# A change to a kernel

A Trainium2 kernel in raw Bass. Each change is traced through the code before it is run; then its result is given, and at the end why.

## The inputs

The reference program's inputs, by name, type and shape:

~~~text
x: float32 [12500, 256]
src: int32 [200000]
dst: int32 [200000]
L0_gnn_W: float32 [256, 512]
L0_gnn_b: float32 [256]
L0_ffn_router_w: float32 [8, 256]
L0_ffn_w1: float32 [8, 256, 256]
L0_ffn_b1: float32 [8, 256]
L0_ffn_w2: float32 [8, 256, 256]
L0_ffn_b2: float32 [8, 256]
~~~

## The kernel

This version passes the check below. Parts that the changes do not touch are left out, as marked.

~~~python
import concourse.bass as bass
from concourse import mybir
from concourse.alu_op_type import AluOpType as ALU
from contextlib import ExitStack
P = 128
N = 12500
D = 256
E = 8
EDGES = 200000
T = (N + P - 1) // P
TAIL = N - (T - 1) * P
NP = T * P
CH = 125
NCH = EDGES // CH
GC = 32
NG = NCH // GC
BITS = 7
EXP0 = 16
POW0 = 4 * 6
GA = 6
H1, H2 = 4, 25
TP = H1 * H2
assert TP >= T
KEY = 16384
B = 7
NB = T // B
XT = 256
RB = 14
R = 1 << RB
assert R >= NP + XT
NT = (2 * NP + E * (XT - 1)) // XT + 1
DUMMY = NT - 2 * NP // XT
ROWS = E * R + DUMMY * XT
SCALE = 64.0
EPS = 1e-5
class Count:
    def __init__(self, eng, sem):
        self.eng, self.sem, self.base, self.n = eng, sem, 0, 0
    def start(self, base):
        self.base, self.n = base, 0
    def done(self, instruction):
        instruction.then_inc(self.sem, 1)
        self.n += 1
    def settle(self):
        self.eng.wait_ge(self.sem, self.base + self.n)
def gnn_moe(nc, x, src_cols, edge_rows, wg, bg, rw, w1, b1, w2, b2, out):
    f32, f16, bf16, i32, u16, u8 = (mybir.dt.float32, mybir.dt.float16, mybir.dt.bfloat16, mybir.dt.int32, mybir.dt.uint16,
                               mybir.dt.uint8)
    ACT = mybir.ActivationFunctionType
    AX = mybir.AxisListType
    ds = bass.ds
    SIZE = {f32: 4, i32: 4, f16: 2, bf16: 2, u16: 2}
    agg_rows = nc.dram_tensor("agg_rows", [NP + P, D], f32).ap()
    tok_rows = nc.dram_tensor("tok_rows", [ROWS, 2 * D], f16).ap()
    y_rows = nc.dram_tensor("y_rows", [NT * XT, D], f32).ap()
    ctx = ExitStack()
    with ctx:
        def sb(name, shape, dt):
            return ctx.enter_context(nc.sbuf_tensor(name, shape, dt))
        def sem(name):
            return ctx.enter_context(nc.semaphore(name))
        xs = sb("xs", [P, T, D], f32)
# ... lines 63 to 65 left out
        rws = sb("rws", [P, 2, E], f32)
        b1s = sb("b1s", [P, E, 2], f32)
# ... lines 68 to 71 left out
        rstd = sb("rstd", [P, T], f32)
        nmr = sb("nmr", [P, T], f32)
# ... lines 74 to 83 left out
        comb = sb("comb", [P, 2, T], f32)
# ... lines 85 to 87 left out
        pow2 = sb("pow2", [P, NG], i32)
# ... lines 89 to 106 left out
        arena = sb("arena", [P, arena_bytes], u8)
        class Arena:
            def __init__(self):
                self.at = 0
            def take(self, shape, dt):
                n = SIZE[dt]
                for s in shape[1:]:
                    n *= s
                a = arena[0:shape[0], self.at:self.at + n].bitcast(dt)
                self.at += (n + 31) // 32 * 32
                assert self.at <= arena_bytes, self.at
                names = "abcd"[:len(shape) - 1]
                if len(names) > 1:
                    a = a.rearrange(f"p ({' '.join(names)}) -> p {' '.join(names)}",
                                    **{k: s for k, s in zip(names, shape[1:])})
                return a
# ... lines 123 to 136 left out
        vbuf = one.take([P, NG, T], u16)
# ... lines 138 to 160 left out
        t32 = three.take([P, B, D], f32)
# ... lines 162 to 181 left out
        which = four.take([P, 2 * T], i32)
# ... lines 183 to 187 left out
        bank = [ctx.enter_context(nc.psum_tensor(f"bank{i}", [P, 512], f32)) for i in range(8)]
        s_src, s_small, s_wg = sem("s_src"), sem("s_small"), sem("s_wg")
# ... lines 190 to 192 left out
        zeroed, iota_ready, consts_ready = sem("zeroed"), sem("iota_ready"), sem("consts_ready")
        pool_done, vec_done = sem("pool_done"), sem("vec_done")
        passed, turn = sem("passed"), sem("turn")
        std_ready, ln_ready, var_ready = sem("std_ready"), sem("ln_ready"), sem("var_ready")
        onehots_ready, onehots_used, last_ready, last_taken = (sem("onehots_ready"), sem("onehots_used"),
                                                               sem("last_ready"), sem("last_taken"))
# ... lines 199 to 204 left out
        cid_ready, scaled, x32_ready = sem("cid_ready"), sem("scaled"), sem("x32_ready")
# ... lines 206 to 209 left out
        pg_full = [sem("pg_full0"), sem("pg_full1")]
        pg_used = sem("pg_used")
# ... lines 212 to 226 left out
        out_ready, s_out = sem("out_ready"), sem("s_out")
        block = ctx.enter_context(nc.Block())
        x_chunk = T // len(s_x)
        def tokens(a, t, n):
            return a[ds(t * P, n * P), :].rearrange("(s p) d -> p s d", p=P)
        @block.sync
        def _(sp):
            sp.dma_start(srcs, src_cols).then_inc(s_src, 16)
            sp.dma_start(bgs[:, :], bg.rearrange("(a d) -> a d", a=1).broadcast_to([P, D])).then_inc(s_small, 16)
            sp.dma_start(wgf, wg).then_inc(s_wg, 16)
            for c in range(len(s_x)):
                n = x_chunk if c < len(s_x) - 1 else x_chunk - 1
                sp.dma_start(xs[:, c * x_chunk:c * x_chunk + n, :], tokens(x, c * x_chunk, n)).then_inc(s_x[c], 16)
            sp.wait_ge(zeroed, 1)
            sp.dma_start(xs[0:TAIL, T - 1, :], x[(T - 1) * P:N, :]).then_inc(s_x[-1], 16)
            sp.dma_start(rws[:, :, :].rearrange("p a e -> p (a e)"), rw).then_inc(s_small, 16)
            sp.dma_start(b1s[:, :, :].rearrange("p a e -> p (a e)"), b1).then_inc(s_small, 16)
            sp.wait_ge(s_small, 48)
            sp.dma_start(agg_rows[NP:NP + P, :], bgs[:, :]).then_inc(s_brow, 16)
            sp.wait_ge(zt_ready, 1)
            for j in range(DUMMY):
                sp.dma_start(tok_rows[E * R + j * XT:E * R + (j + 1) * XT, :].rearrange("(h p) d -> p h d", p=P),
                             zt[:, :, :]).then_inc(dummies_stored, 16)
            sp.wait_ge(brow_zeroed, 1)
            sp.wait_ge(bparts_ready, 1)
            for n in range(3):
                sp.dma_start(brow[n:n + 1, :], bpart[:, n, :]).then_inc(s_brows, 16)
            def load_weight(w, e, c):
                sp.dma_start(wst[:, c, :], w[ds(e, 1), c * P:(c + 1) * P, :].rearrange("e k f -> k (e f)")
                             ).then_inc(s_wst[c], 16)
            def store_agg(i):
                for k in range(2):
                    sp.wait_ge(agg_copied, 2 * i + k + 1)
                    sp.dma_start(agg_rows[ds((2 * i + k) * P, P), :], pb[:, k, :]).then_inc(agg_stored[k], 16)
            def store_and_load(i, c, w, e):
                store_agg(i)
                sp.wait_ge(w_prep, i + 1)
                load_weight(w, e, c)
# ... lines 265 to 281 left out
            for k in range(2):
                sp.wait_ge(scattered[k], 16 * 2 * B * (NB // 2))
            for e in range(E):
                row = sp.value_load(zrow[0:1, e:e + 1], min_val=0, max_val=E * R - XT)
# ... lines 286 to 289 left out
            def load_tile(j, k):
                row = sp.value_load(tab[0:1, 1, ds(j, 1)], min_val=0, max_val=ROWS - XT)
                sp.dma_start(xd[:, k, :, :],
                             tok_rows[ds(row, XT), :].rearrange("(h p) d -> p h d", p=P)).then_inc(xd_full[k], 16)
            def store_tile(j, k):
                sp.wait_ge(y_taken, j + 1)
                sp.dma_start(y_rows[ds(j * XT, XT), :].rearrange("(h p) d -> p h d", p=P),
                             yb[:, k, :, :]).then_inc(y_stored[k], 16)
# ... lines 298 to 312 left out
            with sp.Fori(0, NB - 1) as b:
                sp.wait_ge(out_ready, b + 1)
                sp.dma_start(tokens(out, b * B, B), xs[:, ds(b * B, B), :]).then_inc(s_out, 16)
            sp.wait_ge(out_ready, NB)
            sp.dma_start(tokens(out, (NB - 1) * B, B - 1), xs[:, (NB - 1) * B:T - 1, :]).then_inc(s_out, 16)
            sp.dma_start(out[(T - 1) * P:N, :], xs[0:TAIL, T - 1, :]).then_inc(s_out, 16)
            sp.wait_ge(s_out, 16 * (NB + 1))
        @block.gpsimd
        def _(pool):
            did = Count(pool, pool_done)
            gp = nc.gpsimd
            gp.iota(iota, [[1, P], [0, 2]], 0, 0, allow_small_or_imprecise_dtypes=True).then_inc(iota_ready, 1)
            gp.memset(brow, 0.0).then_inc(brow_zeroed, 1)
            for j in range(GC):
                gp.memset(weigh[:, j // 2, :, j % 2], 2.0 ** (BITS * j + EXP0 - 127)).then_inc(iota_ready, 1)
            gp.memset(zt[:, :, :], 0.0).then_inc(zt_ready, 1)
            gp.memset(onesh, 1.0).then_inc(consts_ready, 1)
            did.done(gp.iota(pow2[:, :].bitcast(f32), [[1, NG]], POW0 // 4, 0, allow_small_or_imprecise_dtypes=True))
            gp.memset(xs[:, T - 1, :], 0.0).then_inc(zeroed, 1)
            gp.memset(one8[:, :], 1.0).then_inc(consts_ready, 1)
            gp.memset(zcol[:, :], 0.0).then_inc(consts_ready, 1)
            gp.memset(eps[:, :], EPS).then_inc(iota_ready, 1)
            gp.iota(nid[:, :], [[P, T]], 0, 1, allow_small_or_imprecise_dtypes=True).then_inc(consts_ready, 1)
            did.done(gp.memset(ident[:, :], 0.0))
            did.done(gp.memset(identh[:, :], 0.0))
            did.settle()
            gp.tensor_scalar(pow2[:, :], pow2[:, :].bitcast(f32), float(4 << 23), None, ALU.mult).then_inc(consts_ready, 1)
            for m in (ident, identh):
                gp.affine_select(out=m[:, :], in_=m[:, :], compare_op=ALU.not_equal, fill=1.0, base=0,
                                 pattern=[[-1, P]], channel_multiplier=1).then_inc(consts_ready, 1)
            def prepare_weight(ws, e, m, c, base):
                did.start(base)
                pool.wait_ge(s_wst[c], 16 * m + 16)
                pool.sem_inc(turn, 1)
                did.done(gp.tensor_scalar(wst[:, c, :], wst[:, c, :], SCALE, None, ALU.mult))
                did.settle()
                high, low = (ws[:, n, ds(e, 1), c, :].rearrange("p e f -> p (e f)") for n in range(2))
                did.done(gp.tensor_copy(high, wst[:, c, :]))
                did.settle()
                gp.tensor_tensor(low, wst[:, c, :], high, ALU.subtract).then_inc(w_prep, 1)
            def low_tokens(i, first):
                for k in range(2):
                    pool.wait_ge(x32_ready, 2 * i + k + 1)
                    if not first:
                        pool.wait_ge(g_ready, 2 * i + k - 1)
                    gp.tensor_tensor(xl[:, k, :], x32[:, k, :], xh[:, k, :], ALU.subtract).then_inc(xl_ready, 1)
            def add_self(i):
                for k in range(2):
                    pool.wait_ge(self_copied, 2 * i + k + 1)
                    xt_ = xs[:, ds(2 * i + k, 1), :].rearrange("p a d -> p (a d)")
                    gp.tensor_tensor(xt_, xt_, sf[:, k, :], ALU.add).then_inc(self_added, 1)
            gp.iota(kcode, [[KEY, CH]], KEY, 0, allow_small_or_imprecise_dtypes=True).then_inc(consts3_ready, 1)
            did.done(gp.memset(tri, 1.0))
# ... lines 366 to 371 left out
            gp.affine_select(out=tri, in_=tri, compare_op=ALU.is_gt, fill=0.0, base=0,
                             pattern=[[1, P]], channel_multiplier=-1).then_inc(consts3_ready, 1)
            pool.wait_ge(s_small, 48)
            low_tokens(0, True)
            before_w = did.n
# ... lines 377 to 388 left out
            def gather_edges(b, k):
                pool.wait_ge(cid_ready, b + 2)
                pool.sem_inc(turn, 1)
                for s in range(B):
                    gp.indirect_dma_start(er[:, k, s, :], None, edge_rows,
                                          bass.IndirectOffsetOnAxis(cst[:, k, s:s + 1], 0)).then_inc(er_full[k], 16)
# ... lines 395 to 400 left out
            pool.wait_ge(s_brow, 16)
            def gather_agg(b, k):
                pool.wait_ge(pidx_ready, b + 1)
                pool.sem_inc(turn, 1)
                for s in range(B):
                    gp.indirect_dma_start(pg[:, k, s, :], None, agg_rows,
                                          bass.IndirectOffsetOnAxis(pidx[:, k, s:s + 1], 0)).then_inc(pg_full[k], 16)
            def scatter_tokens(b, k):
                pool.wait_ge(sidx_ready, b + 1)
                pool.sem_inc(turn, 1)
                for s in range(B):
                    for r in range(2):
                        gp.indirect_dma_start(tok_rows, bass.IndirectOffsetOnAxis(sidx[:, k, r, s:s + 1], 0),
                                              thl[:, k, s, :], None).then_inc(scattered[k], 16)
            gather_agg(0, 0)
            with pool.Fori(0, NB // 2 - 1) as i:
                gather_agg(2 * i + 1, 1)
                scatter_tokens(2 * i, 0)
                gather_agg(2 * i + 2, 0)
                scatter_tokens(2 * i + 1, 1)
            gather_agg(NB - 1, 1)
            scatter_tokens(NB - 2, 0)
            scatter_tokens(NB - 1, 1)
            pool.wait_ge(experts_done, 1)
            def gather_results(b, k):
                pool.wait_ge(yidx_ready, b + 1)
                pool.sem_inc(turn, 1)
                for s in range(B):
                    for r in range(2):
                        gp.indirect_dma_start(yg[:, k, r, s, :], None, y_rows,
                                              bass.IndirectOffsetOnAxis(yidx[:, k, r, s:s + 1], 0)
                                              ).then_inc(yg_full[k], 16)
            with pool.Fori(0, NB // 2) as i:
                for k in range(2):
                    gather_results(2 * i + k, k)
        @block.scalar
        def _(act):
            sc = nc.scalar
            act.wait_ge(var_ready, 1)
            act.wait_ge(iota_ready, 2 + GC)
            sc.activation(rstd[:, :], mv[:, :, 1], ACT.Sqrt, bias=eps[:, :]).then_inc(std_ready, 1)
            act.wait_ge(ln_ready, 1)
            act.wait_ge(s_brows, 48)
            def normalise(i):
                for k in range(2):
                    t = 2 * i + k
                    sc.activation(xn[:, k, :], xs[:, ds(t, 1), :].rearrange("p a d -> p (a d)"), ACT.Identity,
                                  bias=nmr[:, ds(t, 1)], scale=rstd[:, ds(t, 1)]).then_inc(xn_ready, 1)
            def take_transposed(i, first):
                for k in range(2):
                    act.wait_ge(xt_ready, 2 * i + k + 1)
                    sc.activation(xh[:, k, :], bank[k][:, 0:D], ACT.Copy).then_inc(xh_ready, 1)
                    if not first:
                        act.wait_ge(xl_ready, 2 * i + k - 1)
                    sc.activation(x32[:, k, :], bank[k][:, 0:D], ACT.Copy).then_inc(x32_ready, 1)
            def take_products(i, k, first):
                act.wait_ge(g_ready, 2 * i + k + 1)
                if not first:
                    act.wait_ge(agg_stored[k], 16 * i)
                sc.activation(pb[:, k, :], bank[5 + k][:, 0:D], ACT.Copy, scale=1.0 / SCALE).then_inc(agg_copied, 1)
                if not first:
                    act.wait_ge(self_added, 2 * i + k - 1)
                sc.activation(sf[:, k, :], bank[2 + k][:, 0:D], ACT.Copy, scale=1.0 / SCALE).then_inc(self_copied, 1)
            def scale_group(g):
                act.wait_ge(last_taken, g + 1)
                v = vbuf[:, ds(g, 1), :].rearrange("p a t -> p (a t)")
                sc.activation(v.bitcast(bf16), v, ACT.Copy, scale=pow2[:, ds(g, 1)].bitcast(f32)).then_inc(scaled, 1)
            def pair_step(i, first, ahead):
                take_products(i, 0, first)
                if ahead:
                    act.wait_ge(xt_ready, 2 * i + 4)
                    normalise(i + 2)
                take_products(i, 1, first)
                take_transposed(i + 1, False)
                scale_group(i)
            normalise(0)
            take_transposed(0, True)
            normalise(1)
            pair_step(0, True, True)
            with act.Fori(1, T // 2 - 2) as i:
                pair_step(i, False, True)
            pair_step(T // 2 - 2, False, False)
            take_products(T // 2 - 1, 0, False)
            take_products(T // 2 - 1, 1, False)
            for g in range(T // 2 - 1, NG):
                scale_group(g)
            def token_batch(b, k):
                act.wait_ge(var_ready, b + 2)
                sc.activation(rstd[:, ds(b * B, B)], mv[:, ds(b * B, B), 1], ACT.Sqrt,
                              bias=eps[:, :]).then_inc(std_ready, 1)
                act.wait_ge(ln_ready, b + 2)
                for s in range(B):
                    t = b * B + s
                    sc.activation(t32[:, s, :], xs[:, ds(t, 1), :].rearrange("p a d -> p (a d)"), ACT.Identity,
                                  bias=nmr[:, ds(t, 1)], scale=rstd[:, ds(t, 1)]).then_inc(t_ready, 1)
                for s in range(B):
                    act.wait_ge(tt_ready, b * B + s + 1)
                    sc.activation(tT[:, s % 2, :], bank[s % 2][:, 0:D], ACT.Copy).then_inc(ttc_ready, 1)
                act.wait_ge(ldiff_ready, b + 1)
                sc.activation(lex, lg, ACT.Exp).then_inc(lexp_ready, 1)
            with act.Fori(0, NB // 2) as i:
                for k in range(2):
                    token_batch(2 * i + k, k)
            act.wait_ge(tab_ready, 1)
            def take_tokens(j, k, first):
                act.wait_ge(xt4_ready, j + 1)
                if not first:
                    act.wait_ge(h_ready, j - 1)
                sc.activation(xT[:, k, 0, :, :].rearrange("p a b -> p (a b)"),
                              bank[k][:, :].bitcast(f16)[:, 0:2 * XT], ACT.Copy).then_inc(xt4_hi, 1)
            def hidden(j, k, first):
                e = act.value_load(tab[0:1, 0, ds(j, 1)], min_val=0, max_val=E - 1)
                act.wait_ge(h_ready, j + 1)
                if not first:
                    act.wait_ge(hl_ready, j - 1)
                for c in range(2):
                    last = sc.activation(h32[:, k, c, :], bank[2 + k][:, c * XT:(c + 1) * XT], ACT.Gelu,
                                         bias=b1s[:, ds(e, 1), c], scale=1.0 / SCALE)
                last.then_inc(gelu_ready, 1)
            def step_of_two(i, first):
                for k in range(2):
                    take_tokens(2 * i + k + 2, k, False)
                    hidden(2 * i + k + 1, 1 - k, first and k == 0)
# ... lines 524 to 531 left out
        def _(pe):
            mm = nc.tensor.matmul
            pe.wait_ge(consts_ready, 7)
            def group_of_chunks(g, k, first):
                pe.wait_ge(onehots_ready, g + 1)
                if not first:
                    pe.wait_ge(last_taken, g)
                for c in range(GC):
                    last = mm(bank[4][:, 0:TP], oh_lo[:, k, c // 2, :, c % 2], oh_hi[:, c // 2, :, c % 2],
                              start=(c == 0), stop=(c == GC - 1))
                last.then_inc(onehots_used, 1)
            def node_linear(i, k, first):
                pe.wait_ge(xh_ready, 2 * i + k + 1)
                pe.wait_ge(xl_ready, 2 * i + k + 1)
                if not first:
                    pe.wait_ge(self_copied, 2 * i + k - 1)
                    pe.wait_ge(agg_copied, 2 * i + k - 1)
                n = 0
                for c in range(2):
                    for a, w in ((xh, 0), (xh, 1), (xl, 0)):
                        for to, half in ((bank[2 + k], 0), (bank[5 + k], 1)):
                            mm(to[:, 0:D], a[:, k, c * P:(c + 1) * P], wgs[:, w, c, half * D:(half + 1) * D],
                               start=(n == 0), stop=(n == 5 and half == 0))
                        n += 1
                mm(bank[5 + k][:, 0:D], onesh, brow, start=False, stop=True).then_inc(g_ready, 1)
            def node_transposes(i, first):
                for k in range(2):
                    pe.wait_ge(xn_ready, 2 * i + k + 1)
                    if not first:
                        pe.wait_ge(x32_ready, 2 * i + k - 1)
                    for c in range(2):
                        last = nc.tensor.transpose(bank[k][:, c * P:(c + 1) * P], xn[:, k, c * P:(c + 1) * P],
                                                   ident[:, :])
                    last.then_inc(xt_ready, 1)
            def pair_step(i, first):
                node_transposes(i + 1, False)
                node_linear(i, 0, first)
                node_linear(i, 1, first)
# ... lines 570 to 572 left out
            node_transposes(0, True)
            pair_step(0, True)
            group_of_chunks(GA, 0, False)
            pair_step(1, False)
            group_of_chunks(GA + 1, 1, False)
            with pe.Fori(1, (NG - GA) // 2) as i:
                for u in range(2):
                    pair_step(2 * i + u, False)
                    group_of_chunks(2 * i + GA + u, u, False)
            with pe.Fori(NG - GA, T // 2 - 1) as i:
                pair_step(i, False)
            node_linear(T // 2 - 1, 0, False)
            node_linear(T // 2 - 1, 1, False)
            pe.wait_ge(consts3_ready, 7)
            def token_batch(b, k, first):
                for s in range(B + 1):
                    if s < B:
                        pe.wait_ge(t_ready, b * B + s + 1)
                        if not (first and s < 2):
                            pe.wait_ge(ttc_ready, b * B + s - 1)
                        for c in range(2):
                            last = nc.tensor.transpose(bank[s % 2][:, c * P:(c + 1) * P],
                                                       t32[:, s, c * P:(c + 1) * P], ident[:, :])
                        last.then_inc(tt_ready, 1)
                    if s >= 1:
                        q = s - 1
                        pe.wait_ge(ttc_ready, b * B + q + 1)
                        for c in range(2):
                            last = mm(bank[2][:, q * E:(q + 1) * E], tT[:, q % 2, c * P:(c + 1) * P], rws[:, c, :],
                                      start=(c == 0), stop=(c == 1))
                last.then_inc(lg_ready, 1)
                pe.wait_ge(msk_ready, b + 1)
                places = bank[3][:, 0:(B + 1) * E]
                mm(places, tri, msk.rearrange("p a e -> p (a e)"), start=True, stop=False)
                for s in range(B):
                    n = B - s
                    last = mm(bank[3][:, (s + 1) * E:(B + 1) * E].rearrange("p (a e) -> p a e", e=E), ones,
                              msk[:, s:s + 1, :].broadcast_to([P, n, E]), start=False, stop=(s == B - 1))
                last.then_inc(pos_ready, 1)
            token_batch(0, 0, True)
            token_batch(1, 1, False)
            with pe.Fori(1, NB // 2) as i:
                for k in range(2):
                    token_batch(2 * i + k, k, False)
            pe.wait_ge(tab_ready, 1)
            pe.wait_ge(w_prep, 4 * E)
            def tile_in(i, k, j, first):
                pe.wait_ge(xd_full[k], 16 * i + 16)
                if not first:
                    pe.wait_ge(xt4_hi, j - 1)
                    pe.wait_ge(xt4_lo, j - 1)
                for w in range(2):
                    flip = bank[k + 6 * w][:, :].bitcast(f16)
                    for c in range(2):
                        for h in range(2):
                            at = c * XT + h * P
                            last = nc.tensor.transpose(flip[:, at:at + P],
                                                       xd[:, k, h, w * D + c * P:w * D + (c + 1) * P], identh[:, :])
                last.then_inc(xt4_ready, 1)
            def expert_of(j):
                return pe.value_load(tab[0:1, 0, ds(j, 1)], min_val=0, max_val=E - 1)
# ... lines 634 to 661 left out
            def step_of_two(i, first):
                e = [expert_of(2 * i), expert_of(2 * i + 1), expert_of(2 * i + 2)]
                for k in range(2):
                    j = 2 * i + k
                    tile_in(i + 1, k, j + 2, False)
                    tile_hidden(j + 1, 1 - k, e[k + 1], first and k == 0)
                    tile_out(j, k, e[k], first)
# ... lines 669 to 679 left out
        def _(dve):
            ve = nc.vector
            did = Count(dve, vec_done)
            def step(instruction):
                did.done(instruction)
                did.settle()
# ... lines 686 to 692 left out
            did.done(ve.scalar_tensor_tensor(hi2, part, -float(H2), srcs, ALU.mult, ALU.add))
            dve.wait_ge(s_small, 48)
            step(ve.tensor_scalar(brest, bgs[0:1, :], SCALE, None, ALU.mult))
            for n in range(3):
# ... lines 697 to 708 left out
            def layer_statistics(b):
                for s in range(B):
                    did.done(ve.bn_stats(bst3[:, s, :], xs[:, ds(b * B + s, 1), :].rearrange("p a d -> p (a d)")))
                did.settle()
                dve.sem_inc(passed, 1)
                for s in range(B):
                    did.done(ve.bn_aggr(mvb[:, s, :], bst3[:, s, :]))
                did.settle()
                did.done(ve.tensor_copy(mv[:, ds(b * B, B), :], mvb[:, :, :]))
            dve.wait_ge(iota_ready, 2 + GC)
            dve.wait_ge(consts_ready, 7)
            def pairs(table, g):
                return table[:, ds(g * GC, GC)].rearrange("p (c q) -> p c q", q=2).unsqueeze(2)
            def low_onehots(g, k, first):
                if not first:
                    dve.wait_ge(onehots_used, g - 1)
                ve.tensor_tensor(oh_lo[:, k, :, :, :], iota[0:CH, :, :].unsqueeze(1).broadcast_to([CH, GC // 2, P, 2]),
                                 pairs(lo7, g).broadcast_to([CH, GC // 2, P, 2]), ALU.is_equal)
# ... lines 727 to 742 left out
            def take_group(g):
                dve.wait_ge(onehots_used, g + 1)
                sums = bank[4][:, 0:T].bitcast(u16).rearrange("p (t h) -> p t h", h=2)
                ve.tensor_scalar(vbuf[:, ds(g, 1), :].rearrange("p a t -> p (a t)"), sums[:, :, 1], 7, None,
                                  ALU.logical_shift_right).then_inc(last_taken, 1)
            def group(g, k, first, base):
                did.start(base)
                low_onehots(g, k, isinstance(g, int) and g < 2)
                if not first:
                    take_group(g - 1)
                high_onehots(g, first)
            per = 2 * B + 1
            for c in range(len(s_x)):
                if c < GA:
                    group(c, c % 2, c == 0, before)
                    before += 3
                dve.wait_ge(s_x[c], 16 if c < len(s_x) - 1 else 32)
                for k in range(2):
                    did.start(before)
                    layer_statistics(2 * c + k)
                    before += per
            did.settle()
            dve.sem_inc(var_ready, 1)
            dve.wait_ge(std_ready, 1)
            did.done(ve.reciprocal(rstd[:, :], rstd[:, :]))
            did.settle()
            ve.scalar_tensor_tensor(nmr[:, :], mv[:, :, 0], -1.0, rstd[:, :], ALU.mult, ALU.mult).then_inc(ln_ready, 1)
            before += 1
            with dve.Fori(GA // 2, NG // 2) as i:
                for k in range(2):
                    group(2 * i + k, k, False, before + 3 * (2 * i + k - GA))
            did.start(before + 3 * (NG - GA))
            take_group(NG - 1)
            dve.wait_ge(scaled, NG)
            step(ve.tensor_reduce(rstd[:, :], vbuf.bitcast(bf16).rearrange("p g t -> p t g"), AX.X, ALU.max))
            group_of, field = gat, slots[:, 0, :]
            bits = rstd[:, :].bitcast(i32)
            step(ve.tensor_scalar(group_of[:, :], bits, 25, None, ALU.logical_shift_right))
            step(ve.tensor_scalar(group_of[:, :], group_of[:, :], float((POW0 + 4) // 4), 0.0, ALU.subtract, ALU.max))
            step(ve.tensor_scalar(bits, bits, 0x01FF0000, 128 << 23, ALU.bitwise_and, ALU.bitwise_or))
            step(ve.tensor_scalar(nmr[:, :], rstd[:, :], 8.0, float(EXP0), ALU.mult, ALU.subtract))
            step(ve.tensor_scalar(field, nmr[:, :], 293.0, None, ALU.mult))
            step(ve.tensor_scalar(field, field, 11, None, ALU.logical_shift_right))
            step(ve.scalar_tensor_tensor(cid[:, :], group_of[:, :], float(GC), field, ALU.mult, ALU.add))
            dve.sem_inc(cid_ready, 1)
            before2 = did.base + did.n
            PER2 = 9
            def give_chunks(b, k):
                ve.tensor_copy(cst[:, k, :], cid[:, ds(b * B, B)]).then_inc(cid_ready, 1)
            def edge_batch(b, k, i, ahead):
                dve.wait_ge(er_full[k], 16 * B * i + 16 * B)
                did.done(ve.tensor_tensor(ekey, er[:, k, :, CH:2 * CH],
                                          kcode.unsqueeze(1).broadcast_to([P, B, CH]), ALU.add))
                did.done(ve.tensor_tensor(eeq, er[:, k, :, 0:CH],
                                          nid[:, ds(b * B, B)].unsqueeze(2).broadcast_to([P, B, CH]), ALU.is_equal))
                did.settle()
                if ahead:
                    give_chunks(b + 2, k)
                step(ve.tensor_tensor(eeq, eeq, ekey, ALU.mult))
# ... lines 802 to 810 left out
            give_chunks(1, 1)
            with dve.Fori(0, NB // 2 - 1) as i:
                for k in range(2):
                    did.start(before2 + (2 * i + k) * (PER2 - 1))
                    edge_batch(2 * i + k, k, i, True)
            for k in range(2):
                did.start(before2 + (NB - 2 + k) * (PER2 - 1))
                edge_batch(NB - 2 + k, k, NB // 2 - 1, False)
            assert did.n == PER2 - 1
            before3 = did.base + did.n
            dve.sem_inc(gat_ready, 1)
            dve.wait_ge(consts3_ready, 7)
            dve.wait_ge(self_added, 2 * (T // 2))
            def give_rows(b, k):
                did.done(ve.tensor_copy(pidx[:, k, :], gat[:, ds(b * B, B)]))
                did.settle()
                dve.sem_inc(pidx_ready, 1)
            def token_batch(b, k, i, first, ahead):
                def bc(a):
                    return a.unsqueeze(2).broadcast_to([P, B, E])
                if ahead:
                    give_rows(b + 1, 1 - k)
                else:
                    did.n += 1
                dve.wait_ge(pg_full[k], 16 * B * i + 16 * B)
                xb = xs[:, ds(b * B, B), :]
                step(ve.tensor_tensor(xb, xb, pg[:, k, :, :], ALU.add))
                dve.sem_inc(passed, 1)
                layer_statistics(b)
                did.settle()
                dve.sem_inc(var_ready, 1)
                dve.wait_ge(std_ready, b + 2)
                rb, nb = rstd[:, ds(b * B, B)], nmr[:, ds(b * B, B)]
                step(ve.reciprocal(rb, rb))
                ve.scalar_tensor_tensor(nb, mv[:, ds(b * B, B), 0], -1.0, rb, ALU.mult, ALU.mult).then_inc(ln_ready, 1)
                dve.wait_ge(t_ready, b * B + B)
                if not first:
                    dve.wait_ge(scattered[k], 16 * 2 * B * i)
                hi, lo = thl[:, k, :, 0:D], thl[:, k, :, D:2 * D]
                step(ve.tensor_copy(hi, t32))
                step(ve.tensor_tensor(lo, t32, hi, ALU.subtract))
                step(ve.tensor_tensor(xb, xb, t32, ALU.add))
                dve.wait_ge(lg_ready, b + 1)
                m, q, d, c1, c2 = (r7[:, n, :] for n in range(5))
                logit = bank[2][:, 0:B * E].rearrange("p (a e) -> p a e", e=E)
                step(ve.tensor_reduce(m, logit, AX.X, ALU.max))
                did.done(ve.tensor_tensor(lg, logit, bc(m), ALU.subtract))
                did.settle()
                dve.sem_inc(ldiff_ready, 1)
                dve.wait_ge(lexp_ready, b + 1)
                step(ve.tensor_reduce(q, lex, AX.X, ALU.add))
                step(ve.reciprocal(q, q))
                step(ve.tensor_tensor(pr, lex, bc(q), ALU.mult))
                rk = rank.unsqueeze(1).broadcast_to([P, B, E])
                def pick(top, hot):
                    step(ve.tensor_reduce(top, pr, AX.X, ALU.max))
                    step(ve.tensor_tensor(tmp, pr, bc(top), ALU.is_equal))
                    step(ve.tensor_tensor(tmp, tmp, rk, ALU.mult))
                    step(ve.tensor_reduce(q, tmp, AX.X, ALU.max))
                    step(ve.tensor_tensor(hot, rk, bc(q), ALU.is_equal))
                pick(c1, oh1)
                step(ve.scalar_tensor_tensor(pr, oh1, -2.0, pr, ALU.mult, ALU.add))
                pick(c2, oh2)
                step(ve.tensor_tensor(d, c1, c2, ALU.add))
                step(ve.tensor_scalar(d, d, 1e-12, None, ALU.max))
                step(ve.reciprocal(d, d))
                did.done(ve.tensor_tensor(comb[:, 0, ds(b * B, B)], c1, d, ALU.mult))
                did.done(ve.tensor_tensor(comb[:, 1, ds(b * B, B)], c2, d, ALU.mult))
                did.done(ve.tensor_tensor(msk[:, 0:B, :], oh1, oh2, ALU.add))
                did.settle()
                dve.sem_inc(msk_ready, 1)
                dve.wait_ge(pos_ready, b + 1)
                place = bank[3][:, 0:B * E].rearrange("p (a e) -> p a e", e=E)
                step(ve.tensor_tensor(pos, place, base8[:, :].unsqueeze(1).broadcast_to([P, B, E]), ALU.add))
                for r, hot in ((0, oh1), (1, oh2)):
                    step(ve.tensor_tensor(tmp, hot, pos, ALU.mult))
                    step(ve.tensor_reduce(c1 if r == 0 else c2, tmp, AX.X, ALU.add))
                for r, v in ((0, c1), (1, c2)):
                    did.done(ve.tensor_copy(sidx[:, k, r, :], v))
                    did.done(ve.tensor_copy(slots[:, r, ds(b * B, B)], v))
                did.done(ve.tensor_tensor(base8[:, :], base8[:, :], bank[3][:, B * E:(B + 1) * E], ALU.add))
                did.settle()
                dve.sem_inc(sidx_ready, 1)
            step(ve.tensor_copy(base8[:, :], eoff))
            give_rows(0, 0)
            start3 = before3 + 2
            did.start(start3)
            token_batch(0, 0, 0, True, True)
            PER3 = did.n
            did.start(start3 + PER3)
            token_batch(1, 1, 0, True, True)
            with dve.Fori(1, NB // 2 - 1) as i:
                for k in range(2):
                    did.start(start3 + (2 * i + k) * PER3)
                    token_batch(2 * i + k, k, i, False, True)
            did.start(start3 + (NB - 2) * PER3)
            token_batch(NB - 2, 0, NB // 2 - 1, False, True)
            did.start(start3 + (NB - 1) * PER3 - 1)
            token_batch(NB - 1, 1, NB // 2 - 1, False, False)
            step(ve.tensor_copy(zrow[:, :], base8[:, :]))
            dve.sem_inc(zrow_ready, 1)
            step(ve.tensor_tensor(cnt[:, :], base8[:, :], eoff, ALU.subtract))
            step(ve.tensor_scalar(nt8, cnt[:, :], float(XT - 1), None, ALU.add))
            step(ve.tensor_scalar(nt8, nt8, 8, None, ALU.logical_shift_right))
            step(ve.tensor_copy(ntf, nt8))
            step(ve.tensor_tensor_scan(cend, ntf, zero8, 0.0, ALU.add, ALU.add))
            step(ve.tensor_copy(cnt[:, :], cend))
            step(ve.tensor_copy(base8[:, :], ntf))
            step(ve.tensor_tensor_scan(jidx, one8[:, :].broadcast_to([P, NT]), zcol[:, :].broadcast_to([P, NT]), -1.0, ALU.add,
                                       ALU.add))
            step(ve.tensor_tensor(tge, cnt[:, :].unsqueeze(1).broadcast_to([P, NT, E]),
                                  jidx.unsqueeze(2).broadcast_to([P, NT, E]), ALU.is_le))
            step(ve.tensor_reduce(tej, tge, AX.X, ALU.add))
            step(ve.tensor_tensor(tge, tge, base8[:, :].unsqueeze(1).broadcast_to([P, NT, E]), ALU.mult))
            step(ve.tensor_reduce(tst, tge, AX.X, ALU.add))
            step(ve.tensor_tensor(tst, jidx, tst, ALU.subtract))
            step(ve.tensor_scalar(tst, tst, float(XT), None, ALU.mult))
# ... lines 928 to 942 left out
            def take_tokens(j, k, first):
                dve.wait_ge(xt4_ready, j + 1)
                if not first:
                    dve.wait_ge(h_ready, j - 1)
                ve.tensor_copy(xT[:, k, 1, :, :].rearrange("p a b -> p (a b)"),
                               bank[6 + k][:, :].bitcast(f16)[:, 0:2 * XT]).then_inc(xt4_lo, 1)
            def split_hidden(j, k, first):
                dve.wait_ge(gelu_ready, j + 1)
                if not first:
                    dve.wait_ge(y_ready, j - 1)
                ve.tensor_copy(hh[:, k, :, :], h32[:, k, :, :]).then_inc(hh_ready, 1)
                dve.wait_ge(hh_ready, j + 1)
                ve.tensor_tensor(hl[:, k, :, :], h32[:, k, :, :], hh[:, k, :, :], ALU.subtract).then_inc(hl_ready, 1)
            def take_results(i, j, k, first):
                e = dve.value_load(tab[0:1, 0, ds(j, 1)], min_val=0, max_val=E - 1)
                dve.wait_ge(y_ready, j + 1)
                if not first:
                    dve.wait_ge(y_stored[k], 16 * i)
                bias = b2s[:, ds(e, 1), :].broadcast_to([P, 2, D])
                ve.scalar_tensor_tensor(yb[:, k, :, :], bank[4 + k][:, :].rearrange("p (h d) -> p h d", h=2),
                                        1.0 / SCALE, bias, ALU.mult, ALU.add).then_inc(y_taken, 1)
            def step_of_two(i, first):
                for k in range(2):
                    j = 2 * i + k
                    take_tokens(j + 2, k, False)
                    split_hidden(j + 1, 1 - k, first and k == 0)
                    take_results(i, j, k, first)
# ... lines 970 to 978 left out
            take_results(NT // 2 - 1, NT - 1, 1, False)
            def give_slots(b, k, base):
                did.start(base)
                did.done(ve.tensor_copy(yidx[:, k, :, :], slots[:, :, ds(b * B, B)]))
                did.settle()
                dve.sem_inc(yidx_ready, 1)
            def result_batch(b, k, i, ahead, base):
                did.start(base)
                dve.wait_ge(yg_full[k], 16 * 2 * B * i + 16 * 2 * B)
# ... lines 988 to 1005 left out
def kernel(x, src, dst, L0_gnn_W, L0_gnn_b, L0_ffn_router_w, L0_ffn_w1, L0_ffn_b1, L0_ffn_w2, L0_ffn_b2):
# ... lines 1007 to 1026 left out
    args = [nc.dram_tensor(k, v.shape, mb.dt.from_np(v.dtype), kind="ExternalInput").ap() for k, v in arrays.items()]
    out = nc.dram_tensor("out", (N, D), mb.dt.float32, kind="ExternalOutput").ap()
# ... lines 1029 to 1031 left out
~~~

## The check

Each version is built for the chip and then run in the instruction-level simulator with its race detector on. The run must end, and the outputs must be finite and agree with the reference within bounds. A version can fail by a data race, a semaphore race, a deadlock, NaN or inf, wrong values, a read of memory that it has not written, or a refusal by the build. The simulator fills memory that was never written with NaN and refuses most reads of bytes that still belong to an earlier tile. The race detector takes semaphore waits and drains, with what follows from them, as order. Queue order serves between TensorE's matmuls and transposes, except in the row-tile case below; on another engine it does not order a compute instruction's write after an earlier compute instruction's read, whatever the distance. It also counts as data races, when nothing orders them, two engines on one PSUM bank and 32-partition quadrant, reads included; two matmuls from different row tiles of one tiling mode into one bank and quadrant; and two Pool instructions in which different Q7 cores both read or both write the same 16 partitions, the cores being counted from each operand's start partition. A wait on an engine's compute instruction covers its earlier compute instructions. Most reads of SBUF or PSUM bytes last written under another tensor's name are refused, padding included.

## Change 1, to the kernel above

~~~diff
--- before.py
+++ after.py
@@ -233,14 +233,14 @@
         def _(sp):
             sp.dma_start(srcs, src_cols).then_inc(s_src, 16)
             sp.dma_start(bgs[:, :], bg.rearrange("(a d) -> a d", a=1).broadcast_to([P, D])).then_inc(s_small, 16)
+            sp.dma_start(rws[:, :, :].rearrange("p a e -> p (a e)"), rw).then_inc(s_small, 16)
+            sp.dma_start(b1s[:, :, :].rearrange("p a e -> p (a e)"), b1).then_inc(s_small, 16)
             sp.dma_start(wgf, wg).then_inc(s_wg, 16)
             for c in range(len(s_x)):
                 n = x_chunk if c < len(s_x) - 1 else x_chunk - 1
                 sp.dma_start(xs[:, c * x_chunk:c * x_chunk + n, :], tokens(x, c * x_chunk, n)).then_inc(s_x[c], 16)
             sp.wait_ge(zeroed, 1)
             sp.dma_start(xs[0:TAIL, T - 1, :], x[(T - 1) * P:N, :]).then_inc(s_x[-1], 16)
-            sp.dma_start(rws[:, :, :].rearrange("p a e -> p (a e)"), rw).then_inc(s_small, 16)
-            sp.dma_start(b1s[:, :, :].rearrange("p a e -> p (a e)"), b1).then_inc(s_small, 16)
             sp.wait_ge(s_small, 48)
             sp.dma_start(agg_rows[NP:NP + P, :], bgs[:, :]).then_inc(s_brow, 16)
             sp.wait_ge(zt_ready, 1)
@@ -413,14 +413,13 @@
                         gp.indirect_dma_start(tok_rows, bass.IndirectOffsetOnAxis(sidx[:, k, r, s:s + 1], 0),
                                               thl[:, k, s, :], None).then_inc(scattered[k], 16)
             gather_agg(0, 0)
+            gather_agg(1, 1)
             with pool.Fori(0, NB // 2 - 1) as i:
-                gather_agg(2 * i + 1, 1)
-                scatter_tokens(2 * i, 0)
-                gather_agg(2 * i + 2, 0)
-                scatter_tokens(2 * i + 1, 1)
-            gather_agg(NB - 1, 1)
-            scatter_tokens(NB - 2, 0)
-            scatter_tokens(NB - 1, 1)
+                for k in range(2):
+                    gather_agg(2 * i + k + 2, k)
+                    scatter_tokens(2 * i + k, k)
+            for k in range(2):
+                scatter_tokens(NB - 2 + k, k)
             pool.wait_ge(experts_done, 1)
             def gather_results(b, k):
                 pool.wait_ge(yidx_ready, b + 1)
@@ -436,6 +435,15 @@
         @block.scalar
         def _(act):
             sc = nc.scalar
+            def scale_group(g):
+                act.wait_ge(last_taken, g + 1)
+                v = vbuf[:, ds(g, 1), :].rearrange("p a t -> p (a t)")
+                sc.activation(v.bitcast(bf16), v, ACT.Copy, scale=pow2[:, ds(g, 1)].bitcast(f32)).then_inc(scaled, 1)
+            SA = GA - 2
+            act.wait_ge(iota_ready, 2 + GC)
+            act.wait_ge(consts_ready, 7)
+            for g in range(SA):
+                scale_group(g)
             act.wait_ge(var_ready, 1)
             act.wait_ge(iota_ready, 2 + GC)
             sc.activation(rstd[:, :], mv[:, :, 1], ACT.Sqrt, bias=eps[:, :]).then_inc(std_ready, 1)
@@ -461,33 +469,30 @@
                 if not first:
                     act.wait_ge(self_added, 2 * i + k - 1)
                 sc.activation(sf[:, k, :], bank[2 + k][:, 0:D], ACT.Copy, scale=1.0 / SCALE).then_inc(self_copied, 1)
-            def scale_group(g):
-                act.wait_ge(last_taken, g + 1)
-                v = vbuf[:, ds(g, 1), :].rearrange("p a t -> p (a t)")
-                sc.activation(v.bitcast(bf16), v, ACT.Copy, scale=pow2[:, ds(g, 1)].bitcast(f32)).then_inc(scaled, 1)
-            def pair_step(i, first, ahead):
+            def pair_step(i, first, ahead, group):
                 take_products(i, 0, first)
                 if ahead:
                     act.wait_ge(xt_ready, 2 * i + 4)
                     normalise(i + 2)
                 take_products(i, 1, first)
                 take_transposed(i + 1, False)
-                scale_group(i)
+                if group:
+                    scale_group(i + SA)
             normalise(0)
             take_transposed(0, True)
             normalise(1)
-            pair_step(0, True, True)
-            with act.Fori(1, T // 2 - 2) as i:
-                pair_step(i, False, True)
-            pair_step(T // 2 - 2, False, False)
+            pair_step(0, True, True, True)
+            with act.Fori(1, NG - SA) as i:
+                pair_step(i, False, True, True)
+            for i in range(NG - SA, T // 2 - 1):
+                pair_step(i, False, i < T // 2 - 2, False)
             take_products(T // 2 - 1, 0, False)
             take_products(T // 2 - 1, 1, False)
-            for g in range(T // 2 - 1, NG):
-                scale_group(g)
-            def token_batch(b, k):
+            def deviations(b):
                 act.wait_ge(var_ready, b + 2)
                 sc.activation(rstd[:, ds(b * B, B)], mv[:, ds(b * B, B), 1], ACT.Sqrt,
                               bias=eps[:, :]).then_inc(std_ready, 1)
+            def tokens_of(b):
                 act.wait_ge(ln_ready, b + 2)
                 for s in range(B):
                     t = b * B + s
@@ -496,11 +501,16 @@
                 for s in range(B):
                     act.wait_ge(tt_ready, b * B + s + 1)
                     sc.activation(tT[:, s % 2, :], bank[s % 2][:, 0:D], ACT.Copy).then_inc(ttc_ready, 1)
+            def exponentials(b):
                 act.wait_ge(ldiff_ready, b + 1)
                 sc.activation(lex, lg, ACT.Exp).then_inc(lexp_ready, 1)
-            with act.Fori(0, NB // 2) as i:
-                for k in range(2):
-                    token_batch(2 * i + k, k)
+            deviations(0)
+            tokens_of(0)
+            with act.Fori(0, NB - 1) as b:
+                deviations(b + 1)
+                exponentials(b)
+                tokens_of(b + 1)
+            exponentials(NB - 1)
             act.wait_ge(tab_ready, 1)
             def take_tokens(j, k, first):
                 act.wait_ge(xt4_ready, j + 1)
@@ -584,7 +594,7 @@
             node_linear(T // 2 - 1, 0, False)
             node_linear(T // 2 - 1, 1, False)
             pe.wait_ge(consts3_ready, 7)
-            def token_batch(b, k, first):
+            def logits(b, first):
                 for s in range(B + 1):
                     if s < B:
                         pe.wait_ge(t_ready, b * B + s + 1)
@@ -601,6 +611,7 @@
                             last = mm(bank[2][:, q * E:(q + 1) * E], tT[:, q % 2, c * P:(c + 1) * P], rws[:, c, :],
                                       start=(c == 0), stop=(c == 1))
                 last.then_inc(lg_ready, 1)
+            def places_of(b):
                 pe.wait_ge(msk_ready, b + 1)
                 places = bank[3][:, 0:(B + 1) * E]
                 mm(places, tri, msk.rearrange("p a e -> p (a e)"), start=True, stop=False)
@@ -609,11 +620,11 @@
                     last = mm(bank[3][:, (s + 1) * E:(B + 1) * E].rearrange("p (a e) -> p a e", e=E), ones,
                               msk[:, s:s + 1, :].broadcast_to([P, n, E]), start=False, stop=(s == B - 1))
                 last.then_inc(pos_ready, 1)
-            token_batch(0, 0, True)
-            token_batch(1, 1, False)
-            with pe.Fori(1, NB // 2) as i:
-                for k in range(2):
-                    token_batch(2 * i + k, k, False)
+            logits(0, True)
+            with pe.Fori(0, NB - 1) as b:
+                places_of(b)
+                logits(b + 1, False)
+            places_of(NB - 1)
             pe.wait_ge(tab_ready, 1)
             pe.wait_ge(w_prep, 4 * E)
             def tile_in(i, k, j, first):
@@ -774,14 +785,15 @@
             did.start(before + 3 * (NG - GA))
             take_group(NG - 1)
             dve.wait_ge(scaled, NG)
-            step(ve.tensor_reduce(rstd[:, :], vbuf.bitcast(bf16).rearrange("p g t -> p t g"), AX.X, ALU.max))
+            latest, chunk = comb[:, 0, :], comb[:, 1, :]
+            step(ve.tensor_reduce(latest, vbuf.bitcast(bf16).rearrange("p g t -> p t g"), AX.X, ALU.max))
             group_of, field = gat, slots[:, 0, :]
-            bits = rstd[:, :].bitcast(i32)
+            bits = latest.bitcast(i32)
             step(ve.tensor_scalar(group_of[:, :], bits, 25, None, ALU.logical_shift_right))
             step(ve.tensor_scalar(group_of[:, :], group_of[:, :], float((POW0 + 4) // 4), 0.0, ALU.subtract, ALU.max))
             step(ve.tensor_scalar(bits, bits, 0x01FF0000, 128 << 23, ALU.bitwise_and, ALU.bitwise_or))
-            step(ve.tensor_scalar(nmr[:, :], rstd[:, :], 8.0, float(EXP0), ALU.mult, ALU.subtract))
-            step(ve.tensor_scalar(field, nmr[:, :], 293.0, None, ALU.mult))
+            step(ve.tensor_scalar(chunk, latest, 8.0, float(EXP0), ALU.mult, ALU.subtract))
+            step(ve.tensor_scalar(field, chunk, 293.0, None, ALU.mult))
             step(ve.tensor_scalar(field, field, 11, None, ALU.logical_shift_right))
             step(ve.scalar_tensor_tensor(cid[:, :], group_of[:, :], float(GC), field, ALU.mult, ALU.add))
             dve.sem_inc(cid_ready, 1)
@@ -825,31 +837,37 @@
                 did.done(ve.tensor_copy(pidx[:, k, :], gat[:, ds(b * B, B)]))
                 did.settle()
                 dve.sem_inc(pidx_ready, 1)
-            def token_batch(b, k, i, first, ahead):
-                def bc(a):
-                    return a.unsqueeze(2).broadcast_to([P, B, E])
+            def new_features(b, k, half, ahead):
+                dve.wait_ge(pg_full[k], 16 * B * half + 16 * B)
                 if ahead:
-                    give_rows(b + 1, 1 - k)
-                else:
-                    did.n += 1
-                dve.wait_ge(pg_full[k], 16 * B * i + 16 * B)
+                    give_rows(b + 2, k)
                 xb = xs[:, ds(b * B, B), :]
                 step(ve.tensor_tensor(xb, xb, pg[:, k, :, :], ALU.add))
-                dve.sem_inc(passed, 1)
+                dve.sem_inc(pg_used, 1)
                 layer_statistics(b)
                 did.settle()
                 dve.sem_inc(var_ready, 1)
+            def normaliser(b):
                 dve.wait_ge(std_ready, b + 2)
                 rb, nb = rstd[:, ds(b * B, B)], nmr[:, ds(b * B, B)]
                 step(ve.reciprocal(rb, rb))
                 ve.scalar_tensor_tensor(nb, mv[:, ds(b * B, B), 0], -1.0, rb, ALU.mult, ALU.mult).then_inc(ln_ready, 1)
+            def split_tokens(b, k, i, first):
                 dve.wait_ge(t_ready, b * B + B)
                 if not first:
                     dve.wait_ge(scattered[k], 16 * 2 * B * i)
+                xb = xs[:, ds(b * B, B), :]
                 hi, lo = thl[:, k, :, 0:D], thl[:, k, :, D:2 * D]
-                step(ve.tensor_copy(hi, t32))
+                did.done(ve.tensor_copy(hi, t32))
+                did.done(ve.tensor_tensor(xb, xb, t32, ALU.add))
+                did.settle()
                 step(ve.tensor_tensor(lo, t32, hi, ALU.subtract))
-                step(ve.tensor_tensor(xb, xb, t32, ALU.add))
+            def token_batch(b, k, i, first, more, ahead):
+                def bc(a):
+                    return a.unsqueeze(2).broadcast_to([P, B, E])
+                split_tokens(b, k, i, first)
+                if more:
+                    new_features(b + 1, 1 - k, i + k, ahead)
                 dve.wait_ge(lg_ready, b + 1)
                 m, q, d, c1, c2 = (r7[:, n, :] for n in range(5))
                 logit = bank[2][:, 0:B * E].rearrange("p (a e) -> p a e", e=E)
@@ -857,6 +875,8 @@
                 did.done(ve.tensor_tensor(lg, logit, bc(m), ALU.subtract))
                 did.settle()
                 dve.sem_inc(ldiff_ready, 1)
+                if more:
+                    normaliser(b + 1)
                 dve.wait_ge(lexp_ready, b + 1)
                 step(ve.tensor_reduce(q, lex, AX.X, ALU.add))
                 step(ve.reciprocal(q, q))
@@ -893,20 +913,24 @@
                 dve.sem_inc(sidx_ready, 1)
             step(ve.tensor_copy(base8[:, :], eoff))
             give_rows(0, 0)
-            start3 = before3 + 2
+            give_rows(1, 1)
+            new_features(0, 0, 0, True)
+            normaliser(0)
+            start3 = did.base + did.n
             did.start(start3)
-            token_batch(0, 0, 0, True, True)
+            token_batch(0, 0, 0, True, True, True)
             PER3 = did.n
             did.start(start3 + PER3)
-            token_batch(1, 1, 0, True, True)
-            with dve.Fori(1, NB // 2 - 1) as i:
+            token_batch(1, 1, 0, True, True, True)
+            with dve.Fori(1, NB // 2 - 2) as i:
                 for k in range(2):
                     did.start(start3 + (2 * i + k) * PER3)
-                    token_batch(2 * i + k, k, i, False, True)
-            did.start(start3 + (NB - 2) * PER3)
-            token_batch(NB - 2, 0, NB // 2 - 1, False, True)
-            did.start(start3 + (NB - 1) * PER3 - 1)
-            token_batch(NB - 1, 1, NB // 2 - 1, False, False)
+                    token_batch(2 * i + k, k, i, False, True, True)
+            did.start(start3 + (NB - 4) * PER3)
+            token_batch(NB - 4, 0, NB // 2 - 2, False, True, True)
+            token_batch(NB - 3, 1, NB // 2 - 2, False, True, False)
+            token_batch(NB - 2, 0, NB // 2 - 1, False, True, False)
+            token_batch(NB - 1, 1, NB // 2 - 1, False, False, False)
             step(ve.tensor_copy(zrow[:, :], base8[:, :]))
             dve.sem_inc(zrow_ready, 1)
             step(ve.tensor_tensor(cnt[:, :], base8[:, :], eoff, ALU.subtract))
~~~

### Trace

1. Hunks in order.
 - SP: the `rws` and `b1s` loads move earlier (`s_small`).
 - Pool: `gather_agg(1, 1)` goes ahead of the loop, which becomes gather b+2, then scatter b (`pg`, `pidx`, `pg_full`, `sidx_ready`).
 - ACT: `scale_group` starts early with `SA = 4`, and its loop bounds change (`vbuf`, `pow2`, `last_taken`, `scaled`).
 - ACT: `token_batch` splits into `deviations`, `tokens_of` and `exponentials`.
 - PE: `token_batch` splits into `logits` and `places_of` (banks 0 to 3).
 - DVE: the chunk decoding uses `comb` in place of `rstd` and `nmr`.
 - DVE: `token_batch` splits into `new_features`, `normaliser` and `split_tokens`; `give_rows(b + 2, k)` and `pg_used` appear; the driver calls are rewritten.

2. `s_small`. Three DMAs add 16 each, and the printed waits on SP, Pool and DVE all ask for 48, the full total. The Trainium skill's DMA page warns that partial counts say nothing about which bytes landed; 48 of 48 is complete. The move is sound.

3. Early `scale_group`. T=98, NG=50, SA=4. Before the LayerNorm, ACT takes g=0..3, needing `last_taken` 1..4. DVE runs `group(c, ...)` for c<6 before publishing `var_ready`; `take_group(g - 1)` there gives `last_taken`=5. Does PE feed those groups? The prologue lines 570 to 572 are left out, but later PE code starts at `GA`=6 and the passing DVE code already waited for groups 0..4 at this point. `pow2` is ready at `consts_ready` 7: onesh, one8, zcol, nid, pow2 and two selects make seven.

4. Main ACT loop. i=0 scales g=4, the loop i=1..45 scales 5..49, and i=46..96 scales none. The total is 50, matching `dve.wait_ge(scaled, NG)`. At i=45 `last_taken` 50 comes from `take_group(49)`, whose group PE issues after pair step 43. No cycle exists, since PE's pair step 43 waits on ACT's steps only through i=42.

5. `comb` as scratch. `comb[:, 0, :]` and `comb[:, 1, :]` are f32 rows of T, written by `tensor_reduce` and `tensor_scalar` under `step`, so each settles before its reader. The printed later writers are also on DVE, in `token_batch`. Leaving `rstd` matters: `scaled`=50 is now reached before the last `normalise` calls, which read `rstd` and `nmr`. Using `comb` avoids that conflict.

6. ACT and DVE rotation. `normaliser(b+1)` waits `std_ready >= b+3`; `deviations(b+1)` supplies it after `var_ready >= b+3` from `new_features(b+1)`, which DVE runs inside `token_batch(b)` before it waits `lexp_ready`. ACT then runs `exponentials(b)` after `ldiff_ready`. DVE increments that before `normaliser`. So the chain moves for b=0, 6 and 12.

7. `t32` reuse. `tokens_of(b+1)` waits `ln_ready >= b+3`, issued after `split_tokens(b)` settled and after `lg_ready >= b+1`, which covers PE's transposes. Both readers are finished.

8. PE banks. `logits(b+1)` writes bank 2 after `places_of(b)` waited `msk_ready >= b+1`, which follows DVE's settled reads of bank 2. Bank 3 is rewritten only after `msk_ready >= b+2`, after DVE read place b and settled. Banks 0 and 1 keep their `ttc_ready` waits.

9. DVE counts. `half` is `i + k`: batch 1 uses half 0, batch 2 half 1, batch 13 half 6. Rows are given as 0, 1, then 2 from batch 0, up to 13 from batch 11 (called in `token_batch(10)`). The `Fori` loop covers b=2..9, then 10..13 by hand; b=11..13 simply continue `did.n`. `PER3` is uniform for b=0..10.

10. `pidx` reuse. `give_rows(b + 2, k)` overwrites `pidx[:, k, :]` after `dve.wait_ge(pg_full[k], 16 * B * half + 16 * B)`, so the gather that used the old indices has ended. That write is ordered.

11. `pg` reuse. In `new_features`, the order is: wait `pg_full[k]`, `give_rows(b + 2, k)` with `dve.sem_inc(pidx_ready, 1)`, then `step(ve.tensor_tensor(xb, xb, pg[:, k, :, :], ALU.add))`, then `dve.sem_inc(pg_used, 1)`. The Pool side is `pool.wait_ge(pidx_ready, b + 1)`, the turn increment, then the DMAs into `pg[:, k, s, :]`. Can gather b+2 overwrite `pg[:, k]` while batch b is still being added? The body of `gather_agg` is printed in full and has no wait on `pg_used`.

12. Middle trip, b=6, k=0. Before `gather_agg(8, 0)` Pool has run `scatter_tokens(5, 1)`, which waits `sidx_ready >= 6`. DVE publishes that at the end of `token_batch(5)`, and `new_features(6)` with its `pg[:, 0]` add lies inside that batch, settled. So an indirect order exists here. For b=1, `gather_agg(3, 1)` follows `scatter_tokens(0, 0)`, needing `sidx_ready >= 1`, the end of `token_batch(0)`, which contains `new_features(1)`. Also ordered. The last gather, 13, follows scatter 10 and the end of `token_batch(10)`, which contains `new_features(11)`.

13. First trip, b=0, k=0. Pool runs `gather_agg(0, 0)` (`pidx_ready` 1), `gather_agg(1, 1)` (2), then at i=0, k=0 `gather_agg(2, 0)`, needing only `pidx_ready >= 3`. No scatter comes before it. DVE runs `new_features(0, 0, 0, True)` ahead of `token_batch(0)`: after `pg_full[0]`=112 it calls `give_rows(2, 0)`, raising `pidx_ready` to 3, and only then issues the add reading `pg[:, 0, :, :]`. The seven gathers of batch 2 write those same bytes. No wait reaches from the add to the gathers: `pidx_ready` 3 precedes the add, `pg_used` is not awaited there, and `turn` is only an increment. Hence a DMA write and a Vector read of `pg` slot 0 are unordered.

14. Weighing. Counts, deadlock, bank use and scratch all hold on the printed lines. Step 13 is a missing order on every build, independent of timing, and the detector goes by waits rather than by actual overlap. Wrong values would only be a possible consequence. The forecast is a data race on `pg[:, 0]` between `gather_agg(2, 0)` and the first feature add.

Verdict before the run: it fails with a data race (chance of passing: 5 in 100).

### Result

The version failed with a data race.

~~~text
RaceCondition: Single-core race (core 0)
WRITE(arena) without proper synchronization with prior op READ(arena) which is DVE instruction #817, but this WRITE is only synchronized with DVE instructions through #816. The current op is SDMA packets on SWDGE queue 0 (qPoolDynamic) engines 0,1,2,3,4,5,6,7,8,9,10,11,12,13,14,15 (#112 on engine 0).
Prior Instruction I-4156 : DVE TensorTensor out=[dt.float32@xs_set:[[25088, 128], [1, 1792]]] in=[dt.float32@xs_set:[[25088, 128], [1, 1792]], dt.float32@arena_set:[[15000, 128], [1, 1792]]] op=AluOpType.add  update:S[vec_done]++1
Current Instruction I-1063 :  PL DMACopy out=[dt.float32@arena_set:[[15000, 128], [1, 256]]] in=[dt.float32@agg_rows_set:[[256, 12672], [1, 256]], dt.int32@arena_set+9952:[[15000, 128], [1, 1]], R[Pool_last_index_1061]] queue=qPoolDynamic mode=Copy oob_is_err=True cce_op=AluOpType.bypass single_packet=False ant_dge_precooked=False  update:S[pg_full0]+=16
~~~

## Trying a fix

Step 13 found this fault. DVE instruction #817, I-4156, is batch 0's `xb` add reading `pg`; `gather_agg(2, 0)` (I-1063, `pg_full0`) is ordered only through #816, likely the `pidx` copy. Pool must await that add before refilling the slot; `pg_used` already counts settled adds and keeps the early index copy.

~~~diff
--- before.py
+++ after.py
@@ -417,4 +417,5 @@
             with pool.Fori(0, NB // 2 - 1) as i:
                 for k in range(2):
+                    pool.wait_ge(pg_used, 2 * i + k + 1)
                     gather_agg(2 * i + k + 2, k)
                     scatter_tokens(2 * i + k, k)
~~~

Gather b+2 now waits for `pg_used` b+1, raised after batch b's add has settled, so both slots are covered on all 12 looped gathers; gathers 0 and 1 fill fresh slots. The wait closes no cycle, since the add of batch b needs gather b but not gather b+2. DVE's counts stay as they were. What remains is a left-out line that also raises `pg_used`, or a later race that this one hid. Chance of passing: 88 in 100.

The patched version passed the check.

The run confirms that a wait on `pg_used` removes the race; the patched version was not run on a chip. It cures the fault. Only `gather_agg(2, 0)` needed it: the other 11 looped gathers already had that order through the scatters. It gives up only the overlap of gather 2 with batch 0's add, which was the fault. The early index copy stays.

## Why change 1 failed

The rule comes from the code and the message: a semaphore raised before a read cannot order a later write after that read.

In the passing kernel `gather_agg(2 * i + 2, 0)` stood behind `scatter_tokens(2 * i, 0)`, whose `sidx_ready` wait covered the whole earlier batch. A chip has no order between the add and the hoisted gather either; the Trainium skill's overview calls unsynced access to the same memory a real hazard.

The trace in hindsight. The forecast was right. Step 13 decided it, and the result confirms its pair; the patched version passed with an order added at that place.

Step 4 is false in "i=46..96 scales none": T = 98, so `range(NG - SA, T // 2 - 1)` is `range(46, 48)`, which gives 46 and 47 only. Its total of 50 groups holds: 4 + 1 + 45.

Step 12's indirect order recounts correctly: gather 8 follows scatter 5, gather 3 follows scatter 0, and gather 13 follows scatter 10. Step 3 left the PE prologue's unprinted lines open and leaned on the passing DVE waits for groups 0 to 4. The pass showed no second fault.

To carry over. When a gather is hoisted ahead of the scatter whose wait used to order it, check that at least one wait ahead of it still covers the end of the last read of the buffer slot it overwrites, on the first trip too.
